# A change to a kernel

A Trainium2 kernel in raw Bass. Each change is traced through the code before it is run; then its result is given, and at the end why.

## The inputs

The reference program's inputs, by name, type and shape:

~~~text
x: float32 [8, 256, 256]
ctx_768: float32 [8, 256, 192]
g_xattn: float32 [2]
g_ffn: float32 [2]
L0_xattn_q_w: float32 [256, 256]
L0_xattn_q_b: float32 [256]
L0_xattn_kv_w: float32 [192, 512]
L0_xattn_kv_b: float32 [512]
L0_xattn_proj_w: float32 [256, 256]
L0_xattn_proj_b: float32 [256]
L0_ffn_gate_w: float32 [8, 256]
L0_ffn_correction_bias: float32 [8]
L0_ffn_Wg: float32 [8, 256, 128]
L0_ffn_Wu: float32 [8, 256, 128]
L0_ffn_Wd: float32 [8, 128, 256]
L0_ffn_Wg_s: float32 [256, 128]
L0_ffn_Wu_s: float32 [256, 128]
L0_ffn_Wd_s: float32 [128, 256]
L1_xattn_Wq: float32 [256, 256]
L1_xattn_bq: float32 [256]
L1_xattn_Wk: float32 [192, 256]
L1_xattn_bk: float32 [256]
L1_xattn_Wv: float32 [192, 256]
L1_xattn_bv: float32 [256]
L1_xattn_Wo: float32 [256, 256]
L1_xattn_bo: float32 [256]
L1_ffn_Wr: float32 [256, 8]
L1_ffn_br: float32 [8]
L1_ffn_W1: float32 [8, 256, 1024]
L1_ffn_b1: float32 [8, 1024]
L1_ffn_W2: float32 [8, 1024, 256]
L1_ffn_b2: float32 [8, 256]
~~~

## The kernel

This version passes the check below. Parts that the changes do not touch are left out, as marked.

~~~python
from collections import defaultdict, namedtuple
from contextlib import ExitStack
import concourse.bass as bass
from concourse import mybir
F32 = mybir.dt.float32
F32R = mybir.dt.float32r
I32 = mybir.dt.int32
BF16 = mybir.dt.bfloat16
U32 = mybir.dt.uint32
ALU = mybir.AluOpType
ACT = mybir.ActivationFunctionType
AX = mybir.AxisListType.X
P = 128
LOG_P = 7
NB, S, D = 8, 256, 256
CTX = 192
H, HD = 16, 16
TT = S // P
NT = NB * TT
KC = D // P
E0, I0 = 8, 128
NG, TKG, TOPK0 = 4, 2, 4
E1, H1, TOPK1 = 8, 1024, 2
JH = H1 // P
SLOTS = 256
BT = SLOTS // P
BLOCKS = NB * S * TOPK1 // SLOTS + E1 - 1
COLS = BLOCKS * BT
PICKS = TOPK1 * NT
# ... lines 30 to 38 left out
PAIRS = H // 2
CROWS = CTX // 2
# ... lines 41 to 43 left out
SETS = 3
# ... lines 45 to 48 left out
def layer_of(u):
    return u // NB
# ... lines 51 to 54 left out
def make_plan():
    at = defaultdict(list)
# ... lines 57 to 97 left out
    for b in range(NB):
# ... lines 99 to 101 left out
        at[g - 6].append(("reload", b))
        at[g].append(("pick_z", b))
        at[g + 2].append(("stats", ("finish", b)))
        at[g + 4].append(("normal", ("finish", b)))
        at[g + 6].append(("turn", ("finish", b)))
        at[g + 8].append(("logits1", b))
# ... lines 108 to 113 stand in the diff
PLAN = make_plan()
SLOTS_IN_ALL = max(PLAN) // 2 + 3
NORMS = [n for g in sorted(PLAN) for stage, n in PLAN[g] if stage == "stats"]
NORM_NO = {n: i for i, n in enumerate(NORMS)}
XN_NO = {n: i for i, n in enumerate(n for n in NORMS if n[0] != "finish")}
# ... lines 119 to 133 left out
def bank_release(stage, n):
    if stage == "turn":
        return "xnT_ready", NORM_NO[n] + 1
    return {
        "gate_turn": ("gate_wT_ready", 1), "spread_nan": ("keep_ready", 1),
        "mean_v": ("mean_ready", 1), "mean_turn": ("mean_ready", 2), "mean_project": ("zalt_ready", 1),
    }.get(stage) or {
        "ctx": ("ctxT_ready", n + 1), "kprod": ("k_lo", n + 1), "qprod": ("q_lo", n + 1),
        "vprod": ("v_ready", n + 1), "out_bias": ("obias_ready", 2 * n + 2),
        "bias_turn": ("biasT_ready", n + 1), "bias1": ("x_done", n + 1),
        "shift_turn": ("shiftT_ready", n + 1), "turn_values": ("normal_done", n + 1),
        "attn_turn": ("attnT_ready", n + 1), "project": ("z_ready", n - NB + 1) if layer_of(n) else ("x0_ready", n + 1),
        "route0": ("sig_exp", n + 1), "gate_up": ("h_ready", n + 1), "down0": ("x_acc", n + 1),
        "logits1": ("logits_ready", n + 1),
    }[stage]
def share_banks():
    bank_of, uses = {}, []
# ... lines 151 to 157 stand in the diff
            uses.append((stage, n))
    return bank_of
BANK_OF = share_banks()
def build(nc, a, out):
    es = ExitStack()
    first = ExitStack()
    sem = Semaphores(*[es.enter_context(nc.semaphore(name)) for name in SEMAPHORES])
    by_name = dict(zip(SEMAPHORES, sem))
    def sb(name, shape, dt=F32):
        return es.enter_context(nc.sbuf_tensor(name, shape, dt))
    def sba(name, shape, dt=F32):
        return first.enter_context(nc.sbuf_tensor(name, shape, dt))
    qk_dram = [nc.dram_tensor(f"qk_{l}", (NB, 4, D, S), F32).ap() for l in range(2)]
    max_dram = [nc.dram_tensor(f"max_{l}", (NB, 3 * H * TT, P), F32).ap() for l in range(2)]
    ctxT_dram = nc.dram_tensor("ctx_t", (NB, 2, CROWS, S), F32).ap()
# ... lines 173 to 175 left out
    by_query = es.enter_context(nc.psum_tensor("by_query", [P, 2, 512], F32))
    by_key = es.enter_context(nc.psum_tensor("by_key", [P, 2, 512], F32))
    value_bank = es.enter_context(nc.psum_tensor("value_bank", [P, 512], F32))
    banks = [es.enter_context(nc.psum_tensor(f"bank{i}", [P, 512], F32)) for i in range(3)]
    up_bank = [by_query[:, 0, :], by_query[:, 1, :], by_key[:, 0, :], by_key[:, 1, :]]
    turn_bank, down_bank = [value_bank, banks[0]], [banks[1], banks[2]]
# ... lines 182 to 188 left out
    before = sb("before", [P, 8, 8])
    after = sb("after", [P, 8, 8])
    keep_row = sb("keep_row", [P, 1], I32)
    mask = sb("mask", [P, NT, E1], BF16)
    picks = sb("picks", [P, TOPK1, NT, E1])
    tri = sb("tri", [P, P], BF16)
    ones_bf = sb("ones_bf", [P, P], BF16)
    steps = sb("steps", [P, E1, NB * S // SLOTS])
    block_no = sb("block_no", [P, BLOCKS, E1])
    column_row = sb("column_row", [P, COLS])
    place_row = sb("place_row", [P, P])
    expert_row = sb("expert_row", [P, E1])
    part_no = sb("part_no", [P, 1])
    spare_row = sb("spare_row", [P, 1])
# ... lines 203 to 213 stand in the diff
    ob = [sba(f"ob{l}", [P, D]) for l in range(2)]
    w_gate0 = sba("w_gate0", [P, KC, N0, I0])
    w_up0 = sba("w_up0", [P, KC, N0, I0])
# ... lines 217 to 224 stand in the diff
    ctxT = [sba(f"ctxT{i}", [CROWS, 2, S]) for i in range(3)]
    split = [(sba(f"hi{i}", [P, KC, S], F32R), sba(f"lo{i}", [P, KC, S], F32R)) for i in range(2)]
    rowmax = [sba(f"rowmax{i}", [P, H, TT]) for i in range(2)]
    shift = sba("shift", [P, 3, H * TT])
    shiftT = sba("shiftT", [3 * H * TT, P])
# ... lines 230 to 235 left out
    attnT = sba("attnT", [P, KC, S])
    summed = sba("summed", [P, TT, D])
    nan_sum = sba("nan_sum", [P, NB, 2, KC])
    ctx_sum = sba("ctx_sum", [CROWS, 2, NB])
# ... lines 240 to 261 left out
    b1 = sb("b1", [E1, H1])
    cnt = sb("cnt", [P, 6, E1])
    over = sb("over", [P, E1, NB * S // SLOTS])
    cum = sb("cum", [P, E1, E1])
    slots_all = sb("slots_all", [P, NT, E1])
    slots_pick = sb("slots_pick", [P, TOPK1, NT, E1])
    slot_f = sb("slot_f", [P, PICKS])
    slot_i = sb("slot_i", [P, 3, PICKS], I32)
    place_tile = sb("place_tile", [P, 2, PICKS])
    at_place = sb("at_place", [P, PICKS, P], BF16)
    in_tile = sb("in_tile", [P, PICKS, COLS])
    in_tile_no = sb("in_tile_no", [P, PICKS, 2, COLS], BF16)
    ended = sb("ended", [P, BLOCKS, E1])
    block_e = sb("block_e", [P, BLOCKS])
    block_i = sb("block_i", [P, BLOCKS], I32)
    onehot = sb("onehot", [P, BLOCKS, E1])
    onehotT = sb("onehotT", [P, BLOCKS])
# ... lines 279 to 281 left out
    w1_raw = [sb(f"w1_{i}", [P, KC, H1]) for i in range(2)]
    w2_raw = [sb(f"w2_{i}", [P, JH, D]) for i in range(2)]
# ... lines 284 to 291 left out
    rows_in = (sem.rows_in0, sem.rows_in1, sem.rows_in2, sem.rows_in3)
    w1_in, w2_in = (sem.w1_in0, sem.w1_in1), (sem.w2_in0, sem.w2_in1)
# ... lines 294 to 315 left out
    def everything_is_stored(engine):
        engine.wait_ge(sem.counted, NB)
        engine.wait_ge(sem.weights1_done, NB)
        engine.wait_ge(sem.exp1_done, NB)
        for stored in rows_out:
            engine.wait_ge(stored, 32)
        engine.wait_ge(sem.x_out, 16 * NB)
        engine.wait_ge(sem.pad_out, 32)
    block = es.enter_context(nc.Block())
    @block.sync
    def _(sp):
# ... lines 327 to 408 left out
        def load_stacks(u):
            l, b, i = layer_of(u), batch_of(u), u % SETS
            sp.wait_ge(sem.ones_filled, min(u + 1, SETS))
            if u >= SETS:
                sp.wait_ge(sem.qk2_done, PAIRS * (u - SETS + 1))
            sp.wait_ge(sem.k_out, 32 * (u + 1))
            for blk in range(PARTS):
                src = qk_dram[l][b, 2 + blk % 2].rearrange("(h two d) s -> two d h s", two=2, d=HD)
                for side in range(2):
                    o = HALF * side + blk * HD
                    sp.dma_start(stack_k[i][o:o + HD, :, :].bitcast(F32), src[side]).then_inc(k_in[i], 16)
            sp.wait_ge(sem.q_out, 32 * (u + 1))
            for blk in range(PARTS):
                src = qk_dram[l][b, blk // 2].rearrange("(h two d) s -> two d h s", two=2, d=HD)
                for side in range(2):
                    o = HALF * side + blk * HD
                    sp.dma_start(stack_q[i][o:o + HD, :, :].bitcast(F32), src[side]).then_inc(q_in[i], 16)
        def place_shift(u):
# ... lines 427 to 431 left out
            for side in range(2):
                o = HALF * side + FULL
                sp.dma_start(stack_q[u % SETS][o:o + 2, :, :].bitcast(F32), src[side]).then_inc(sem.shift_in, 16)
# ... lines 435 to 448 left out
        def store_z(u):
            if layer_of(u) and batch_of(u) < KEPT_FROM:
# ... lines 451 to 453 left out
        def reload(b):
# ... lines 455 to 458 left out
            if b < KEPT_FROM:
                sp.wait_ge(sem.z_out, 16 * (b + 1))
                sp.dma_start(z_rows[b % 4], z_dram[b].rearrange("(t p) d -> p t d", p=P)).then_inc(z_in[b % 4], 16)
            sp.dma_start(alt_row[b % 4], zalt_dram[b].partition_broadcast(P)).then_inc(z_in[b % 4], 16)
# ... lines 463 to 468 stand in the diff
                         wide_rows[b % 4]).then_inc(rows_out[b % 4], 16)
        sp.dma_start(g_raw[:, 0:2], a["g_xattn"].partition_broadcast(P)).then_inc(sem.gates_in, 16)
        sp.dma_start(g_raw[:, 2:4], a["g_ffn"].partition_broadcast(P)).then_inc(sem.gates_in, 16)
        load_x(0)
# ... lines 473 to 479 stand in the diff
                load_lower(u, p + 1)
# ... lines 481 to 501 stand in the diff
        def open_bank(stage, n):
            no, freed = BANK_OF[stage, n]
            if freed:
                pe.wait_ge(by_name[freed[0]], freed[1])
            return banks[no]
        def ctx(u):
            if layer_of(u):
                return
            bank = open_bank("ctx", u)
            pe.wait_ge(ctx_in[u % 2], 16 * (u // 2 + 1))
            for k in range(2):
                for t in range(TT):
                    o = k * S + t * P
                    tr = pe.transpose(bank[0:CROWS, o:o + P], ctx_tok[u % 2][:, t, k * CROWS:(k + 1) * CROWS], ident[:, :])
# ... lines 516 to 521 left out
        def kprod(u):
# ... lines 523 to 526 left out
            for mt in range(KC):
                for k in range(2):
                    mm = pe.matmul(bank[:, mt * S:mt * S + S], wkv[l][:, k, mt * P:mt * P + P], c[:, k, :],
                                   start=k == 0, stop=k == 1)
            mm.then_inc(sem.k_mm, 1)
        def vprod(u):
            l, c = layer_of(u), ctxT[u % 3]
            bank = open_bank("vprod", u)
            for kt in range(2):
                for k in range(2):
                    mm = pe.matmul(bank[:, kt * D:kt * D + D], c[:, k, kt * P:kt * P + P], wkv[l][:, k, D:2 * D],
                                   start=k == 0, stop=k == 1)
            mm.then_inc(sem.v_mm, 1)
        def out_bias(l):
            bank = open_bank("out_bias", l)
            pe.wait_ge(sem.wq_ready, l + 1)
            for k in range(KC):
                mm = pe.matmul(bank[:, 0:D], vb[l][:, k:k + 1].broadcast_to([P, P]), wo[l][:, k, :], start=k == 0,
                               stop=k == 1)
            mm.then_inc(sem.obias_mm, 1)
# ... lines 547 to 556 left out
        def qprod(u):
            l, no = layer_of(u), NORM_NO["query", u]
            bank = open_bank("qprod", u)
            pe.wait_ge(sem.xnT_ready, no + 1)
            for mt in range(KC):
                for k in range(KC):
                    mm = pe.matmul(bank[:, mt * S:mt * S + S], wq[l][:, k, mt * P:mt * P + P], turned_of(("query", u))[:, k, :],
                                   start=k == 0, stop=k == 1)
            mm.then_inc(sem.q_mm, 1)
        def scores_by_query(u, p):
            i, sq, sk = PAIRS * u + p, stack_q[u % SETS], stack_k[u % SETS]
            if p == 0:
                pe.wait_ge(k_in[u % SETS], 32 * PARTS * (u // SETS + 1))
                pe.wait_ge(q_in[u % SETS], 32 * PARTS * (u // SETS + 1))
            if i:
                pe.wait_ge(sem.max_done, i)
            for t in range(TT):
                for side in range(2):
                    rows = slice(HALF * side, HALF * side + FULL)
                    mm = pe.matmul(by_query[:, side, t * S:t * S + S], sq[rows, p, t * P:t * P + P], sk[rows, p, :],
                                   start=True, stop=True)
            mm.then_inc(sem.qk1_done, 1)
# ... lines 579 to 583 left out
        def scores_by_key(u, p):
# ... lines 585 to 587 left out
            if i > PAIRS * NB:
                pe.wait_ge(sem.clip_done, i - PAIRS * NB)
            elif i:
                pe.wait_ge(sem.exp_done, i)
            for kt in range(2):
                for side in range(2):
                    rows = slice(HALF * side, HALF * side + ROWS)
                    mm = pe.matmul(by_key[:, side, kt * S:kt * S + S], sk[rows, p, kt * P:kt * P + P], sq[rows, p, :],
                                   start=True, stop=True)
            mm.then_inc(sem.qk2_done, 1)
        def weigh_values(u, j):
# ... lines 599 to 605 left out
            for kt in range(2):
                for c in range(4):
                    mm = pe.matmul(value_bank[32 * c:32 * c + 32, o:o + S], values[u % 2][:, kt, 4 * j + c, :],
# ... lines 609 to 626 left out
        def project(u):
            bank = open_bank("project", u)
            pe.wait_ge(sem.attnT_ready, u + 1)
            for t in range(TT):
                for k in range(KC):
                    mm = pe.matmul(bank[:, t * D:t * D + D], attnT[:, k, t * P:t * P + P], wo[layer_of(u)][:, k, :],
# ... lines 633 to 640 left out
        def route0(b):
            no = NORM_NO["ffn0", b]
# ... lines 643 to 645 left out
            for t in range(TT):
                for k in range(KC):
                    mm = pe.matmul(bank[:, t * E0:t * E0 + E0], turned_of(("ffn0", b))[:, k, t * P:t * P + P], gate_wT[:, k, :],
                                   start=k == 0, stop=k == 1)
            mm.then_inc(sem.routed0, 1)
        def gate_up(i):
            b, n = divmod(i, N0)
            e, no = (n - 1 if n else E0), NORM_NO["ffn0", b]
            bank = open_bank("gate_up", i)
            pe.wait_ge(sem.xnT_ready, no + 1)
            for half, w in enumerate((w_gate0, w_up0)):
                for k in range(KC):
                    mm = pe.matmul(bank[:, half * S:half * S + S], w[:, k, e, :], turned_of(("ffn0", b))[:, k, :],
                                   start=k == 0, stop=k == 1)
            mm.then_inc(sem.gu_done, 1)
        def down0(i):
# ... lines 662 to 665 left out
            for t in range(TT):
                mm = pe.matmul(bank[:, t * D:t * D + D], hidden0[i % 6][:, t * P:t * P + P], w_down0[:, e, :],
                               start=True, stop=True)
            mm.then_inc(sem.y_done, 1)
# ... lines 670 to 673 left out
        def mean_v(_):
            bank = open_bank("mean_v", 0)
            pe.wait_ge(sem.ctxT_ready, NB)
            for k in range(2):
                mm = pe.matmul(bank[0:NB, 0:D], ctx_sum[:, k, :], wkv[1][:, k, D:2 * D], start=k == 0, stop=k == 1)
            mm.then_inc(sem.mean_mm, 1)
# ... lines 680 to 685 left out
        def mean_project(_):
            bank = open_bank("mean_project", 0)
            pe.wait_ge(sem.mean_ready, 2)
            for k in range(KC):
                mm = pe.matmul(bank[0:NB, 0:D], vmT[:, k, :], wo[1][:, k, :], start=k == 0, stop=k == 1)
            mm.then_inc(sem.mean_mm, 1)
        def logits1(b):
            no = NORM_NO["finish", b]
            bank = open_bank("logits1", b)
            pe.wait_ge(sem.router_in, 32)
            pe.wait_ge(sem.xnT_ready, no + 1)
            for t in range(TT):
                for k in range(KC):
                    mm = pe.matmul(bank[:, t * E1:t * E1 + E1], turned_of(("finish", b))[:, k, t * P:t * P + P], wr[:, k, :],
                                   start=k == 0, stop=k == 1)
            mm.then_inc(sem.logits_mm, 1)
        def count1(b):
            counts = by_query[:, 0, :]
            if b == 0:
                pe.wait_ge(sem.max_done, PAIRS * UNITS)
            pe.wait_ge(sem.mask_ready, b + 1)
            for t in range(TT * b, TT * b + TT):
# ... lines 708 to 714 left out
                mm = pe.matmul(counts[:, NT * E1:NT * E1 + E1], ones_bf[:, :], mask[:, t, :],
                               start=False, stop=t == NT - 1, skip_group_check=True)
            mm.then_inc(sem.counted, 1)
# ... lines 718 to 723 left out
        def bias1(b):
# ... lines 725 to 727 left out
            for t in range(TT):
                mm = pe.matmul(bank[:, t * D:t * D + D], wT[:, t * P:t * P + P], b2[:, :], start=True, stop=True)
            mm.then_inc(sem.bias1_mm, 1)
        stages = {"ctx": ctx, "kprod": kprod, "vprod": vprod, "turn": turn, "qprod": qprod, "out_bias": out_bias,
# ... lines 732 to 735 left out
                  "logits1": logits1, "count1": count1}
        pe.wait_ge(sem.const, 1)
        for g in range(SLOTS_IN_ALL):
            v, q = divmod(g - base(0), PAIRS)
            if 0 <= v < UNITS:
                scores_by_query(v, q)
            for stage, n in PLAN[2 * g]:
                if stage in stages:
                    stages[stage](n)
            u, p = divmod(g - base(0) - LAG, PAIRS)
            if 0 <= u < UNITS:
                scores_by_key(u, p)
            u, p = divmod(g - base(0) - LAG - 2, PAIRS)
            if 0 <= u < UNITS and p % 2 == 0:
                weigh_values(u, p // 2)
# ... lines 751 to 762 stand in the diff
                pe.wait_ge(sem.at_place_ready, i // (PICKS // 4) + 1)
# ... lines 764 to 769 stand in the diff
            pe.wait_ge(rows_in[i % 4], 32 * (i // 4 + 1))
            for k in range(KC):
                for t in range(BT):
                    o = k * SLOTS + t * P
                    tr = pe.transpose(turn_bank[i % 2][:, o:o + P], xs_in[i % 4][:, t, k * P:k * P + P], ident[:, :])
            tr.then_inc(sem.xs_turned, 1)
        def up(i):
            (h1, l1), (xh, xl) = w1_split[i % 2], xs_split[i % 3]
            pe.wait_ge(sem.xs_lo, i + 1)
            pe.wait_ge(sem.w1_lo, i + 1)
            for pair in range(JH // 2):
# ... lines 781 to 784 left out
                for half in range(2):
                    j = 2 * pair + half
                    products = [(wt, xt, k) for k in range(KC) for wt, xt in ((h1, xh), (h1, xl), (l1, xh))]
                    for n, (wt, xt, k) in enumerate(products):
                        mm = pe.matmul(up_bank[pair][:, half * SLOTS:half * SLOTS + SLOTS], wt[:, k, j * P:j * P + P],
                                       xt[:, k, :], start=n == 0, stop=n == len(products) - 1)
                mm.then_inc(sem.up_mm, 1)
        def down(i):
# ... lines 793 to 797 left out
            pe.wait_ge(sem.w2_lo, i + 1)
            for j in range(JH):
                if j % 2 == 0:
                    pe.wait_ge(sem.h_lo, 4 * i + j // 2 + 1)
                for t in range(BT):
                    for n, (ht, wt) in enumerate(((hh, h2), (hh, l2), (hl, h2))):
                        mm = pe.matmul(bank[:, t * D:t * D + D], ht[:, j, t * P:t * P + P], wt[:, j, :],
                                       start=j == 0 and t == 0 and n == 0, stop=j == JH - 1 and n == 2,
                                       skip_group_check=True)
            mm.then_inc(sem.down_mm, 1)
# ... lines 808 to 817 left out
    def _(ac):
        def ctx(u):
# ... lines 820 to 865 left out
        def normal(norm):
            kind, n = norm
            no = NORM_NO[norm]
# ... lines 869 to 880 left out
            ac.wait_ge(sem.rstd, no + 1)
# ... lines 882 to 885 left out
        def turn(norm):
            no = NORM_NO[norm]
# ... lines 888 to 897 left out
            ac.wait_ge(sem.turned, no + 1)
# ... lines 899 to 906 left out
        def exponentials(u, p):
# ... lines 908 to 910 left out
            if layer_of(u):
                ac.wait_ge(sem.clip_done, i - PAIRS * NB + 1)
# ... lines 913 to 950 left out
        def soft1(b):
# ... lines 952 to 956 left out
        stages = {"ctx": ctx, "kprod": kprod, "qprod": qprod, "vprod": vprod, "mean_v": mean_v, "normal": normal,
                  "turn": turn, "shift_turn": shift_turn, "bias_turn": bias_turn, "take": take, "attn_turn": attn_turn, "gate_turn": gate_turn, "route0": route0, "gate_up": gate_up,
                  "mean_turn": mean_turn, "soft1": soft1}
        for g in range(SLOTS_IN_ALL):
            for stage, n in PLAN[2 * g - 1] + PLAN[2 * g]:
                if stage in stages:
                    stages[stage](n)
# ... lines 964 to 972 stand in the diff
        def split_w1(i):
            if i >= 2:
                ac.wait_ge(sem.up_mm, 4 * (i - 1))
            ac.wait_ge(w1_in[i % 2], 16 * (i // 2 + 1))
            ac.activation(w1_split[i % 2][0][:, :, :], w1_raw[i % 2][:, :, :], ACT.Copy).then_inc(sem.w1_hi, 1)
        def split_w2(i):
            if i >= 2:
                ac.wait_ge(sem.down_mm, i - 1)
            ac.wait_ge(w2_in[i % 2], 16 * (i // 2 + 1))
            ac.activation(w2_split[i % 2][0][:, :, :], w2_raw[i % 2][:, :, :], ACT.Copy).then_inc(sem.w2_hi, 1)
# ... lines 983 to 1026 left out
    def _(dv):
# ... lines 1028 to 1033 left out
        def stats(norm):
            no = NORM_NO[norm]
            s, m, _ = norm_small[no % 3]
            x_ready(dv, *norm)
            b = norm[1] % NB
            if no >= 3:
                dv.wait_ge(sem.norm_done, no - 2)
# ... lines 1041 to 1043 left out
            dv.wait_ge(sem.stats_done, no + 1)
# ... lines 1045 to 1047 left out
        def out_bias(l):
# ... lines 1049 to 1052 left out
            dv.scalar_tensor_tensor(ob[l][:, :], banks[BANK_OF["out_bias", l][0]][:, 0:D], tg[:, l:l + 1], ob[l][:, :],
                                    ALU.mult, ALU.add).then_inc(sem.obias_ready, 1)
# ... lines 1055 to 1191 left out
        def gate_up(i):
# ... lines 1193 to 1196 left out
            dv.scalar_tensor_tensor(tmp[:, :], th[:, :], 1.0, bank[:, 0:S], ALU.add, ALU.mult).then_inc(sem.half_done, 1)
# ... lines 1198 to 1216 left out
        def any_nan(_):
# ... lines 1218 to 1221 left out
            dv.tensor_reduce(flag[:, 0:1], nan_sum[:, :, :, :].rearrange("p b w m -> p (b w m)"), AX, ALU.add).then_inc(
                sem.flag_chain, 1)
            dv.wait_ge(sem.flag_chain, 2)
            dv.tensor_tensor(flag[:, 1:2], flag[:, 0:1], flag[:, 0:1], ALU.is_equal).then_inc(sem.flag_ready, 1)
        def spread_nan(_):
# ... lines 1227 to 1230 left out
            dv.tensor_scalar(keep_row[:, :], zero_row[:, 0:1], flag[:, 2:3], None, ALU.add).then_inc(sem.keep_ready, 1)
        def mean_project(_):
            dv.wait_ge(sem.mean_mm, 3)
            dv.scalar_tensor_tensor(zalt, banks[BANK_OF["mean_project", 0][0]][0:NB, 0:D], tg[0:NB, 1:2], ob[1][0:NB, :],
                                    ALU.mult, ALU.add).then_inc(sem.zalt_ready, 1)
        def pick_z(b):
# ... lines 1237 to 1243 left out
            if b == NB - 1:
                dv.wait_ge(sem.x_acc, N0 * (b + 1))
                dv.wait_ge(sem.z_picked, b + 1)
                dv.tensor_tensor(x_tiles(b), x_tiles(b), z_rows[b % 4], ALU.add).then_inc(sem.x_final, 1)
        def bias1(b):
            dv.wait_ge(sem.norm_done, NORM_NO["finish", b] + 1)
            dv.wait_ge(sem.bias1_mm, b + 1)
            dv.tensor_tensor(x_tiles(b), banks[BANK_OF["bias1", b][0]][:, :].rearrange("p (t d) -> p t d", t=TT), x_tiles(b),
                             ALU.add).then_inc(sem.x_done, 1)
        def logits1(b):
# ... lines 1254 to 1259 left out
            dv.tensor_tensor(lg, banks[BANK_OF["logits1", b][0]][:, 0:TT * E1].rearrange("p (t e) -> p t e", t=TT),
                             br[:, :].unsqueeze(1).broadcast_to([P, TT, E1]), ALU.add).then_inc(sem.logits_ready, 1)
            dv.wait_ge(sem.logits_ready, b + 1)
            rank_of(lg, r1[:, 1, :, :], E1)
            dv.tensor_scalar(mask[:, tiles, :], r1[:, 1, :, :], TOPK1 - 0.5, None, ALU.is_lt).then_inc(sem.mask_ready, 1)
# ... lines 1265 to 1271 left out
            link(dv.tensor_tensor(r1[:, 2, :, :], r1[:, 2, :, :], r1[:, 3, :, :], ALU.add))
            linked()
            dv.tensor_tensor(r1[:, 2, :, :], r1[:, 2, :, :], r1[:, 7, :, 0:1].broadcast_to([P, TT, E1]),
                             ALU.subtract).then_inc(sem.soft_ready, 1)
        def weights1(b):
            r1, tiles = route1[b % 2], slice(TT * b, TT * b + TT)
            dv.wait_ge(sem.exp1_done, b + 1)
            link(dv.tensor_reduce(r1[:, 7, :, 1], r1[:, 3, :, :], AX, ALU.add))
            linked()
            link(dv.reciprocal(r1[:, 7, :, 2], r1[:, 7, :, 1]))
            linked()
            link(dv.tensor_scalar(r1[:, 7, :, 3], r1[:, 7, :, 2], tg[:, 3:4], None, ALU.mult))
            linked()
            link(dv.tensor_tensor(r1[:, 4, :, :], r1[:, 3, :, :], r1[:, 7, :, 3:4].broadcast_to([P, TT, E1]), ALU.mult))
# ... lines 1286 to 1291 stand in the diff
            op.then_inc(sem.ones_filled, 1)
        fill_ones(0)
        dv.wait_ge(attn_w_in[0], ATTN_W)
        dv.tensor_scalar(qkb[0][:, 0, :], qkb[0][:, 0, :], QSCALE, None, ALU.mult)
        dv.tensor_scalar(wq[0][:, :, :], wq[0][:, :, :], QSCALE, None, ALU.mult).then_inc(sem.wq_ready, 1)
        for v in values:
            dv.memset(v[:, :, :, HD:2 * HD], 1.0)
        dv.wait_ge(sem.const, 1)
# ... lines 1300 to 1306 stand in the diff
                    stages[stage](n)
            if g == base(0) - 2:
                for i in range(1, SETS):
                    fill_ones(i)
            v, q = divmod(g - base(0), PAIRS)
            if 0 <= v < UNITS:
                maxima(v, q)
                if q == PAIRS - 1:
                    shifts(v)
            for stage, n in PLAN[2 * g]:
                if stage in stages:
                    stages[stage](n)
            u, p = divmod(g - base(0) - LAG, PAIRS)
            if NB <= u < UNITS:
                clip(u, p)
            if g == base(NB) - 20:
# ... lines 1323 to 1386 stand in the diff
        tabled()
        table(dv.scalar_tensor_tensor(tok[:, 2, :], down_bank[0][:, COLS:2 * COLS], -1.0, tok[:, 1, :], ALU.add, ALU.add))
        tabled()
        dv.tensor_tensor(token_i[:, :], tok[:, 2, :], tok[:, 0, :], ALU.add).then_inc(sem.tokens_ready, 1)
        def split_w1(i):
            dv.wait_ge(sem.w1_hi, i + 1)
            dv.tensor_tensor(w1_split[i % 2][1][:, :, :], w1_raw[i % 2][:, :, :],
                             w1_split[i % 2][0][:, :, :].bitcast(F32), ALU.subtract).then_inc(sem.w1_lo, 1)
        def split_w2(i):
            dv.wait_ge(sem.w2_hi, i + 1)
            dv.tensor_tensor(w2_split[i % 2][1][:, :, :], w2_raw[i % 2][:, :, :],
                             w2_split[i % 2][0][:, :, :].bitcast(F32), ALU.subtract).then_inc(sem.w2_lo, 1)
        def split_rows(i):
# ... lines 1400 to 1405 left out
            dv.tensor_tensor(own[i % 4][:, 0, :, :], xs_in[i % 4][:, :, D:WIDE],
                             onehot[:, i:i + 1, :].broadcast_to([P, BT, E1]), ALU.mult).then_inc(sem.own_chain, 1)
            dv.wait_ge(sem.own_chain, i + 1)
            dv.tensor_reduce(own[i % 4][:, 1, :, 0], own[i % 4][:, 0, :, :], AX, ALU.add).then_inc(sem.own_ready, 1)
        def hidden(i):
# ... lines 1411 to 1413 left out
            for pair in range(JH // 2):
                n = 4 * i + pair
                part = slice(2 * pair, 2 * pair + 2)
                dv.wait_ge(sem.relu_done, n + 1)
                dv.tensor_copy(hh[:, part, :], relu[pair]).then_inc(sem.h_hi, 1)
# ... lines 1419 to 1424 stand in the diff
        split_w2(0)
        split_w1(1)
        hidden(0)
        for i in range(BLOCKS):
            if i + 2 < BLOCKS:
                split_rows(i + 2)
            if i + 1 < BLOCKS:
                hidden(i + 1)
            if i + 2 < BLOCKS:
                split_w1(i + 2)
            if i + 1 < BLOCKS:
                split_w2(i + 1)
    @block.gpsimd
    def _(po):
        made = [0]
        def made_const(op):
            made[0] += 1
            op.then_inc(sem.ident_ready, 1)
            po.wait_ge(sem.ident_ready, made[0])
# ... lines 1444 to 1448 left out
        made_const(po.affine_select(out=ident[:, :], in_=ident[:, :], compare_op=ALU.not_equal, fill=1.0, base=0,
                                    pattern=[[-1, P]], channel_multiplier=1))
# ... lines 1451 to 1471 left out
        def chained(op):
            roots[0] += 1
            op.then_inc(sem.rstd_chain, 1)
            po.wait_ge(sem.rstd_chain, roots[0])
        def stats(norm):
            no = NORM_NO[norm]
            _, m, r = norm_small[no % 3]
            if no >= 3:
                po.wait_ge(sem.norm_done, no - 2)
            po.wait_ge(sem.moments, no + 1)
# ... lines 1482 to 1488 left out
            po.tensor_tensor(r[:, 4, :], r[:, 5, :], r[:, 3, :], ALU.mult).then_inc(sem.rstd, 1)
        def add_out_bias(u):
            if layer_of(u):
                return
            po.wait_ge(sem.norm_done, NORM_NO["query", u] + 1)
            po.wait_ge(sem.obias_ready, 2)
            po.tensor_tensor(x_tiles(u), x_tiles(u), ob[0][:, :].unsqueeze(1).broadcast_to([P, TT, D]),
                             ALU.add).then_inc(sem.x_plus, 1)
        def pick_z(b):
            if b == NB - 1:
                return
            po.wait_ge(sem.x_acc, N0 * (b + 1))
            po.wait_ge(sem.z_picked, b + 1)
            po.tensor_tensor(x_tiles(b), x_tiles(b), z_rows[b % 4], ALU.add).then_inc(sem.x_final, 1)
        stages = {"stats": stats, "vprod": add_out_bias, "pick_z": pick_z}
        for f in range(2 * SLOTS_IN_ALL):
            for stage, n in PLAN[f - 1]:
# ... lines 1506 to 1514 stand in the diff
                po.wait_ge(sem.xs_turned, i - 3)
                po.wait_ge(sem.own_chain, i - 3)
            for t in range(BT):
                po.indirect_dma_start(xs_in[i % 4][:, t, :], None, xn1_dram[:, :], bass.IndirectOffsetOnAxis(
                    ap=token_i[:, BT * i + t:BT * i + t + 1].bitcast(U32), axis=0)).then_inc(rows_in[i % 4], 16)
        for i in range(4):
            gather(i)
        for i in range(BLOCKS):
            if i + 4 < BLOCKS:
                gather(i + 4)
            po.wait_ge(sem.y_ready, i + 1)
            for t in range(BT):
                n = BT * i + t
                if n:
                    po.wait_ge(sem.added, 16 * n)
                po.indirect_dma_start(out[:, :], bass.IndirectOffsetOnAxis(
                    ap=token_i[:, n:n + 1].bitcast(U32), axis=0), ysb[i % 3][:, t, :], None,
                    compute_op=ALU.add).then_inc(sem.added, 16)
# ... lines 1533 to 1547 left out
~~~

## The check

Each version is built for the chip and then run in the instruction-level simulator with its race detector on. The run must end, and the outputs must be finite and agree with the reference within bounds. A version can fail by a data race, a semaphore race, a deadlock, NaN or inf, wrong values, a read of memory that it has not written, or a refusal by the build. The simulator fills memory that was never written with NaN and refuses most reads of bytes that still belong to an earlier tile. The race detector takes semaphore waits and drains, with what follows from them, as order. Queue order serves between TensorE's matmuls and transposes, except in the row-tile case below; on another engine it does not order a compute instruction's write after an earlier compute instruction's read, whatever the distance. It also counts as data races, when nothing orders them, two engines on one PSUM bank and 32-partition quadrant, reads included; two matmuls from different row tiles of one tiling mode into one bank and quadrant; and two Pool instructions in which different Q7 cores both read or both write the same 16 partitions, the cores being counted from each operand's start partition. A wait on an engine's compute instruction covers its earlier compute instructions. Most reads of SBUF or PSUM bytes last written under another tensor's name are refused, padding included.

## Change 1, to the kernel above

~~~diff
--- before.py
+++ after.py
@@ -108,6 +108,8 @@
         at[g + 9].append(("soft1", b))
         at[max(g + 10, 2 * base(UNITS) + 1 + b)].append(("count1", b))
         at[g + 11].append(("weights1", b))
+        if b == NB - 1:
+            at[g + 12].append(("tables", 0))
         at[g + 13].append(("bias_turn", b))
         at[g + 15].append(("bias1", b))
     return at
@@ -151,7 +153,7 @@
     for g in sorted(PLAN):
         for stage, n in PLAN[g]:
             if stage in ("load", "stack", "stats", "normal", "take", "groups0", "ranks0", "weights0", "any_nan",
-                         "reload", "pick_z", "soft1", "count1", "weights1") or (stage == "ctx" and layer_of(n)):
+                         "reload", "pick_z", "soft1", "count1", "weights1", "tables") or (stage == "ctx" and layer_of(n)):
                 continue
             i = len(uses)
             bank_of[stage, n] = (i % 3, bank_release(*uses[i - 3]) if i >= 3 else None)
@@ -203,11 +205,13 @@
     tile_start = sb("tile_start", [P, TOPK1 * NT])
     row_no = sb("row_no", [P, 1])
     b2 = sb("b2", [E1, D])
+    wq = [sba(f"wq{l}", [P, KC, D]) for l in range(2)]
+    wkv = [sba(f"wkv{l}", [CROWS, 2, 2 * D]) for l in range(2)]
+    stack_q = [sba(f"stack_q{i}", [P, PAIRS, S], F32R) for i in range(SETS)]
+    stack_k = [sba(f"stack_k{i}", [P, PAIRS, S], F32R) for i in range(SETS)]
     norm_small = [(sba(f"stats{i}", [P, TT, 6]), sba(f"moments{i}", [P, TT, 2]), sba(f"rstd{i}", [P, 6, TT]))
                   for i in range(3)]
     ctx_tok = [sba(f"ctx_tok{i}", [P, TT, CTX]) for i in range(2)]
-    wq = [sba(f"wq{l}", [P, KC, D]) for l in range(2)]
-    wkv = [sba(f"wkv{l}", [CROWS, 2, 2 * D]) for l in range(2)]
     wo = [sba(f"wo{l}", [P, KC, D]) for l in range(2)]
     qkb = [sba(f"qkb{l}", [P, 2, KC]) for l in range(2)]
     vb = [sba(f"vb{l}", [P, KC]) for l in range(2)]
@@ -217,8 +221,6 @@
     w_down0 = sba("w_down0", [P, N0, D])
     gate_wT = sba("gate_wT", [P, KC, E0])
     corr = sba("corr", [P, E0])
-    stack_q = [sba(f"stack_q{i}", [P, PAIRS, S], F32R) for i in range(SETS)]
-    stack_k = [sba(f"stack_k{i}", [P, PAIRS, S], F32R) for i in range(SETS)]
     values = [sba(f"values{i}", [P, 2, H, 2 * HD]) for i in range(2)]
     xn = [sba(f"xn{i}", [P, TT, D]) for i in range(2)]
     xnT = [sba(f"xnT{i}", [P, KC, S]) for i in range(3)]
@@ -463,6 +465,24 @@
         def store_x(b):
             sp.wait_ge(sem.x_done, b + 1)
             sp.dma_start(out[b * S:b * S + S, :].rearrange("(t p) d -> p t d", p=P), x_tiles(b)).then_inc(sem.x_out, 16)
+        def load_w1(i):
+            no = sp.value_load(block_i[0:1, i:i + 1], min_val=0, max_val=E1 - 1)
+            if i >= 2:
+                sp.wait_ge(sem.w1_lo, i - 1)
+            sp.dma_start(w1_raw[i % 2][:, :, :], a["L1_ffn_W1"][bass.ds(no, 1)].rearrange("e (k p) n -> p (e k) n", p=P)
+                         ).then_inc(w1_in[i % 2], 16)
+        def load_w2(i):
+            no = sp.value_load(block_i[0:1, i:i + 1], min_val=0, max_val=E1 - 1)
+            if i >= 2:
+                sp.wait_ge(sem.w2_lo, i - 1)
+            sp.dma_start(w2_raw[i % 2][:, :, :], a["L1_ffn_W2"][bass.ds(no, 1)].rearrange("e (j p) n -> p (e j) n", p=P)
+                         ).then_inc(w2_in[i % 2], 16)
+        def first_weights(_):
+            sp.wait_ge(sem.counted, NB)
+            sp.dma_start(b1[:, :], a["L1_ffn_b1"]).then_inc(sem.biases_in, 16)
+            sp.wait_ge(sem.block_ready, 1)
+            for i in range(2):
+                load_w1(i)
         def store_rows(b):
             sp.wait_ge(sem.weights1_done, b + 1)
             sp.dma_start(xn1_dram[b * S:b * S + S, :].rearrange("(t p) d -> p t d", p=P),
@@ -473,7 +493,7 @@
         load_ctx(0)
         stages = {"load": load, "ctx": context, "kprod": store_keys, "qprod": store_queries, "stack": load_stacks,
                   "shift_turn": place_shift, "mean_project": store_alternative, "project": store_z, "reload": reload,
-                  "weights1": store_rows, "bias1": store_x}
+                  "weights1": store_rows, "bias1": store_x, "tables": first_weights}
         for g in range(SLOTS_IN_ALL):
             u, p = divmod(g - base(0) - LAG, PAIRS)
             if NB <= u < UNITS and 1 <= p < PAIRS - 1:
@@ -481,21 +501,11 @@
             for stage, n in PLAN[2 * g - 3] + PLAN[2 * g - 2]:
                 if stage in stages:
                     stages[stage](n)
-        everything_is_stored(sp)
-        sp.dma_start(b1[:, :], a["L1_ffn_b1"]).then_inc(sem.biases_in, 16)
+        sp.wait_ge(rows_in[0], 32)
         for i in range(BLOCKS):
-            sp.wait_ge(sem.block_ready, 1)
-            no = sp.value_load(block_i[0:1, i:i + 1], min_val=0, max_val=E1 - 1)
             if i >= 2:
-                sp.wait_ge(sem.w1_lo, i - 1)
-            sp.dma_start(w1_raw[i % 2][:, :, :], a["L1_ffn_W1"][bass.ds(no, 1)].rearrange("e (k p) n -> p (e k) n", p=P)
-                         ).then_inc(w1_in[i % 2], 16)
-            if i == 0:
-                sp.wait_ge(rows_in[0], 32)
-            if i >= 2:
-                sp.wait_ge(sem.w2_lo, i - 1)
-            sp.dma_start(w2_raw[i % 2][:, :, :], a["L1_ffn_W2"][bass.ds(no, 1)].rearrange("e (j p) n -> p (e j) n", p=P)
-                         ).then_inc(w2_in[i % 2], 16)
+                load_w1(i)
+            load_w2(i)
         sp.wait_ge(sem.added, 16 * COLS)
     @block.tensor
     def _(pe):
@@ -751,12 +761,6 @@
             for stage, n in PLAN[2 * g + 1]:
                 if stage in stages:
                     stages[stage](n)
-        pe.wait_ge(sem.biases_in, 16)
-        pe.wait_ge(sem.onehotT_ready, 1)
-        for j in range(JH):
-            mm = pe.matmul(down_bank[1][:, j * BLOCKS:j * BLOCKS + BLOCKS], b1[:, j * P:j * P + P], onehotT[0:E1, :],
-                           start=True, stop=True)
-        mm.then_inc(sem.b1_mm, 1)
         pe.wait_ge(sem.tile_no, 2)
         for i in range(PICKS):
             if i % (PICKS // 4) == 0:
@@ -764,6 +768,13 @@
             mm = pe.matmul(down_bank[0][:, 0:2 * COLS], at_place[:, i, :], in_tile_no[:, i, :, :].rearrange("p a b -> p (a b)"),
                            start=i == 0, stop=i == PICKS - 1)
         mm.then_inc(sem.tokens_mm, 1)
+        pe.wait_ge(sem.x_done, NB)
+        pe.wait_ge(sem.biases_in, 16)
+        pe.wait_ge(sem.onehotT_ready, 1)
+        for j in range(JH):
+            mm = pe.matmul(down_bank[1][:, j * BLOCKS:j * BLOCKS + BLOCKS], b1[:, j * P:j * P + P], onehotT[0:E1, :],
+                           start=True, stop=True)
+        mm.then_inc(sem.b1_mm, 1)
         def turn_rows(i):
             if i >= 2:
                 pe.wait_ge(sem.xs_lo, i - 1)
@@ -964,9 +975,9 @@
             u, p = divmod(g - base(0) - LAG, PAIRS)
             if 0 <= u < UNITS:
                 exponentials(u, p)
-        everything_is_stored(ac)
         ac.wait_ge(sem.in_tile_ready, 1)
         ac.activation(in_tile_no[:, :, 1, :], in_tile[:, :, :], ACT.Copy, scale=row_no[:, 0:1]).then_inc(sem.tile_no, 1)
+        everything_is_stored(ac)
         ac.wait_ge(sem.b1_mm, 1)
         ac.activation(b1_all[:, :, :].rearrange("p j b -> p (j b)"), down_bank[1][:, 0:JH * BLOCKS], ACT.Copy).then_inc(
             sem.b1_ready, 1)
@@ -1286,6 +1297,68 @@
             linked()
             dv.tensor_tensor(wide_rows[b % 4][:, :, D:WIDE], r1[:, 4, :, :], mask[:, tiles, :], ALU.mult).then_inc(
                 sem.weights1_done, 1)
+        chain = [0]
+        def c(i):
+            return cnt[:, i, :]
+        def table(op):
+            chain[0] += 1
+            op.then_inc(sem.table_chain, 1)
+        def tabled():
+            dv.wait_ge(sem.table_chain, chain[0])
+        def tables(_):
+            dv.wait_ge(sem.counted, NB)
+            table(dv.tensor_copy(c(0), by_query[:, 0, NT * E1:NT * E1 + E1]))
+            tabled()
+            table(dv.tensor_tensor(over[:, :, :], c(0).unsqueeze(2).broadcast_to([P, E1, NB * S // SLOTS]), steps[:, :, :],
+                                   ALU.is_gt))
+            tabled()
+            table(dv.tensor_reduce(c(1), over[:, :, :], AX, ALU.add))
+            tabled()
+            table(dv.tensor_tensor(cum[:, :, :], before[:, :, :], c(1).unsqueeze(1).broadcast_to([P, E1, E1]), ALU.mult))
+            tabled()
+            table(dv.tensor_reduce(c(2), cum[:, :, :], AX, ALU.add))
+            tabled()
+            table(dv.tensor_scalar(c(4), c(2), float(SLOTS), None, ALU.mult))
+            table(dv.tensor_tensor(c(3), c(2), c(1), ALU.add))
+            tabled()
+            table(dv.tensor_tensor(ended[:, :, :], block_no[:, :, :], c(3).unsqueeze(1).broadcast_to([P, BLOCKS, E1]),
+                                   ALU.is_ge))
+            tabled()
+            table(dv.tensor_reduce(block_e[:, :], ended[:, :, :], AX, ALU.add))
+            tabled()
+            table(dv.tensor_scalar(block_e[:, :], block_e[:, :], E1 - 1.0, None, ALU.min))
+            tabled()
+            dv.tensor_copy(block_i[:, :], block_e[:, :]).then_inc(sem.block_ready, 1)
+            dv.tensor_scalar(onehotT[:, :], block_e[:, :], part_no[:, 0:1], None, ALU.is_equal).then_inc(sem.onehotT_ready, 1)
+            table(dv.tensor_tensor(slots_all[:, :, :], by_query[:, 0, 0:NT * E1].rearrange("p (t e) -> p t e", e=E1),
+                                   c(4).unsqueeze(1).broadcast_to([P, NT, E1]), ALU.add))
+            tabled()
+            table(dv.tensor_tensor(slots_pick[:, :, :, :], picks[:, :, :, :],
+                                   slots_all[:, :, :].unsqueeze(1).broadcast_to([P, TOPK1, NT, E1]), ALU.mult))
+            tabled()
+            table(dv.tensor_reduce(slot_f[:, :], slots_pick[:, :, :, :].rearrange("p r t e -> p (r t) e"), AX, ALU.add))
+            tabled()
+            table(dv.tensor_copy(slot_i[:, 0, :], slot_f[:, :]))
+            tabled()
+            table(dv.tensor_scalar(slot_i[:, 1, :], slot_i[:, 0, :], P - 1, None, ALU.bitwise_and))
+            table(dv.tensor_scalar(slot_i[:, 2, :], slot_i[:, 0, :], LOG_P, None, ALU.logical_shift_right))
+            tabled()
+            table(dv.tensor_copy(place_tile[:, :, :], slot_i[:, 1:3, :]))
+            tabled()
+            dv.tensor_tensor(in_tile[:, :, :], place_tile[:, 1, :].unsqueeze(2).broadcast_to([P, PICKS, COLS]),
+                             column_row[:, :].unsqueeze(1).broadcast_to([P, PICKS, COLS]), ALU.is_equal).then_inc(
+                sem.in_tile_ready, 1)
+            dv.wait_ge(sem.in_tile_ready, 1)
+            dv.tensor_tensor(in_tile_no[:, :, 0, :], in_tile[:, :, :], tile_start[:, :].unsqueeze(2).broadcast_to(
+                [P, PICKS, COLS]), ALU.mult).then_inc(sem.tile_no, 1)
+            quarter = PICKS // 4
+            for q in range(4):
+                part = slice(q * quarter, (q + 1) * quarter)
+                dv.tensor_tensor(at_place[:, part, :], place_tile[:, 0, part].unsqueeze(2).broadcast_to([P, quarter, P]),
+                                 place_row[:, :].unsqueeze(1).broadcast_to([P, quarter, P]), ALU.is_equal).then_inc(
+                    sem.at_place_ready, 1)
+            table(dv.tensor_tensor(onehot[:, :, :], expert_row[:, :].unsqueeze(1).broadcast_to([P, BLOCKS, E1]),
+                                   block_e[:, :].unsqueeze(2).broadcast_to([P, BLOCKS, E1]), ALU.is_equal))
         def fill_ones(i):
             for side in range(2):
                 op = dv.memset(stack_k[i][HALF * side + 32:HALF * side + 64, :, :].bitcast(F32), 1.0)
@@ -1300,7 +1373,7 @@
         stages = {"stats": stats, "kprod": kprod, "qprod": qprod, "out_bias": out_bias, "bias1": bias1,
                   "turn_values": turn_values, "project": project, "route0": route0, "groups0": groups0, "ranks0": ranks0,
                   "weights0": weights0, "gate_up": gate_up, "down0": down0, "any_nan": any_nan, "spread_nan": spread_nan,
-                  "mean_project": mean_project, "pick_z": pick_z, "logits1": logits1, "weights1": weights1}
+                  "mean_project": mean_project, "pick_z": pick_z, "logits1": logits1, "weights1": weights1, "tables": tables}
         for g in range(SLOTS_IN_ALL):
             for stage, n in PLAN[2 * g - 1]:
                 if stage in stages:
@@ -1323,64 +1396,6 @@
                 dv.wait_ge(attn_w_in[1], ATTN_W)
                 dv.tensor_scalar(qkb[1][:, 0, :], qkb[1][:, 0, :], QSCALE, None, ALU.mult)
                 dv.tensor_scalar(wq[1][:, :, :], wq[1][:, :, :], QSCALE, None, ALU.mult).then_inc(sem.wq_ready, 1)
-        everything_is_stored(dv)
-        chain = [0]
-        def c(i):
-            return cnt[:, i, :]
-        def table(op):
-            chain[0] += 1
-            op.then_inc(sem.table_chain, 1)
-        def tabled():
-            dv.wait_ge(sem.table_chain, chain[0])
-        table(dv.tensor_copy(c(0), by_query[:, 0, NT * E1:NT * E1 + E1]))
-        tabled()
-        table(dv.tensor_tensor(over[:, :, :], c(0).unsqueeze(2).broadcast_to([P, E1, NB * S // SLOTS]), steps[:, :, :],
-                               ALU.is_gt))
-        tabled()
-        table(dv.tensor_reduce(c(1), over[:, :, :], AX, ALU.add))
-        tabled()
-        table(dv.tensor_tensor(cum[:, :, :], before[:, :, :], c(1).unsqueeze(1).broadcast_to([P, E1, E1]), ALU.mult))
-        tabled()
-        table(dv.tensor_reduce(c(2), cum[:, :, :], AX, ALU.add))
-        tabled()
-        table(dv.tensor_scalar(c(4), c(2), float(SLOTS), None, ALU.mult))
-        table(dv.tensor_tensor(c(3), c(2), c(1), ALU.add))
-        tabled()
-        table(dv.tensor_tensor(slots_all[:, :, :], by_query[:, 0, 0:NT * E1].rearrange("p (t e) -> p t e", e=E1),
-                               c(4).unsqueeze(1).broadcast_to([P, NT, E1]), ALU.add))
-        tabled()
-        table(dv.tensor_tensor(slots_pick[:, :, :, :], picks[:, :, :, :],
-                               slots_all[:, :, :].unsqueeze(1).broadcast_to([P, TOPK1, NT, E1]), ALU.mult))
-        tabled()
-        table(dv.tensor_reduce(slot_f[:, :], slots_pick[:, :, :, :].rearrange("p r t e -> p (r t) e"), AX, ALU.add))
-        tabled()
-        table(dv.tensor_copy(slot_i[:, 0, :], slot_f[:, :]))
-        tabled()
-        table(dv.tensor_scalar(slot_i[:, 1, :], slot_i[:, 0, :], P - 1, None, ALU.bitwise_and))
-        table(dv.tensor_scalar(slot_i[:, 2, :], slot_i[:, 0, :], LOG_P, None, ALU.logical_shift_right))
-        tabled()
-        table(dv.tensor_copy(place_tile[:, :, :], slot_i[:, 1:3, :]))
-        tabled()
-        dv.tensor_tensor(in_tile[:, :, :], place_tile[:, 1, :].unsqueeze(2).broadcast_to([P, PICKS, COLS]),
-                         column_row[:, :].unsqueeze(1).broadcast_to([P, PICKS, COLS]), ALU.is_equal).then_inc(
-            sem.in_tile_ready, 1)
-        table(dv.tensor_tensor(ended[:, :, :], block_no[:, :, :], c(3).unsqueeze(1).broadcast_to([P, BLOCKS, E1]),
-                               ALU.is_ge))
-        tabled()
-        table(dv.tensor_reduce(block_e[:, :], ended[:, :, :], AX, ALU.add))
-        tabled()
-        table(dv.tensor_scalar(block_e[:, :], block_e[:, :], E1 - 1.0, None, ALU.min))
-        tabled()
-        dv.tensor_copy(block_i[:, :], block_e[:, :]).then_inc(sem.block_ready, 1)
-        dv.tensor_scalar(onehotT[:, :], block_e[:, :], part_no[:, 0:1], None, ALU.is_equal).then_inc(sem.onehotT_ready, 1)
-        table(dv.tensor_tensor(onehot[:, :, :], expert_row[:, :].unsqueeze(1).broadcast_to([P, BLOCKS, E1]),
-                               block_e[:, :].unsqueeze(2).broadcast_to([P, BLOCKS, E1]), ALU.is_equal))
-        quarter = PICKS // 4
-        for q in range(4):
-            part = slice(q * quarter, (q + 1) * quarter)
-            dv.tensor_tensor(at_place[:, part, :], place_tile[:, 0, part].unsqueeze(2).broadcast_to([P, quarter, P]),
-                             place_row[:, :].unsqueeze(1).broadcast_to([P, quarter, P]), ALU.is_equal).then_inc(
-                sem.at_place_ready, 1)
         dv.wait_ge(sem.tokens_mm, 1)
         table(dv.tensor_scalar(tok[:, 0, :], down_bank[0][:, COLS:2 * COLS], 0.0, spare_row[:, 0:1], ALU.is_equal, ALU.mult))
         table(dv.tensor_copy(tok[:, 1, :], down_bank[0][:, 0:COLS]))
@@ -1419,6 +1434,7 @@
                 dv.wait_ge(sem.h_hi, n + 1)
                 dv.tensor_tensor(hl[:, part, :], relu[pair], hh[:, part, :].bitcast(F32), ALU.subtract).then_inc(sem.h_lo, 1)
         tabled()
+        everything_is_stored(dv)
         split_w1(0)
         split_rows(0)
         split_rows(1)
@@ -1506,9 +1522,6 @@
                 if stage in stages:
                     stages[stage](n)
         everything_is_stored(po)
-        po.wait_ge(sem.in_tile_ready, 1)
-        po.tensor_tensor(in_tile_no[:, :, 0, :], in_tile[:, :, :], tile_start[:, :].unsqueeze(2).broadcast_to(
-            [P, PICKS, COLS]), ALU.mult).then_inc(sem.tile_no, 1)
         po.wait_ge(sem.tokens_ready, 1)
         def gather(i):
             if i >= 4:
~~~

### Trace

1. The hunks, in order.
 - `make_plan`: adds `("tables", 0)` at `g + 12` of the last batch.
 - `share_banks`: adds "tables" to the stages that take no bank.
 - Allocation: `wq`, `wkv`, `stack_q`, `stack_k` move to the front of the `first` region.
 - sync: adds `load_w1`, `load_w2`, `first_weights` (`b1`, `block_i`, `w1_raw`; `counted`, `block_ready`, `biases_in`, `w1_in`). Its `everything_is_stored` goes, and `rows_in[0] >= 32` now stands ahead of all `w2_raw` loads.
 - tensor: the token matmuls (`banks[1]`) come before the b1 matmuls (`banks[2]`), with an `x_done` wait between them.
 - scalar: the `in_tile_no` half comes before `everything_is_stored(ac)`.
 - vector: the tables become a stage, the other `in_tile_no` half moves here, and `everything_is_stored(dv)` stands before `split_w1(0)`.
 - gpsimd: loses its `in_tile_no` multiply.

2. Plan and banks. Slot `g + 12` lies below `g + 15`, so `max(PLAN)` is unchanged. With "tables" in the skip list, `len(uses)` does not move, and `BANK_OF` is the same. Without that entry `bank_release("tables", 0)` would raise KeyError. Closed.

3. Which live tensors lie under the early table writes? `b1` and the tensors after it reuse the `first` region. Bytes per partition now at its front:
 - `wq` 2 x 2048 = 4096, `wkv` 2 x 4096 = 8192
 - `stack_q` 3 x 8192 = 24576, `stack_k` 24576
 - Sum: 61440.

 Late side, with BLOCKS = 16 + 7 = 23, COLS = 46, PICKS = 32: `b1` 4096, `cnt` 192, `over` 256, `cum` 256, `slots_all` 512, `slots_pick` 1024, `slot_f` 128, `slot_i` 384, `place_tile` 256, together 7104. `at_place` 8192 gives 15296. `in_tile` and `in_tile_no`, 5888 each, give 27072. `ended` 736, `block_e` 92, `block_i` 92, `onehot` 736, `onehotT` 92 give 28820. The three lines left out there plausibly hold `tok`, `token_i` and `b1_all`, about 1.5 KiB, so near 30.3 KB. `w1_raw` 2 x 8192 ends near 46.7 KB, and `w2_raw` near 63.1 KB. The end of the first stack and the start of the second are partly left out. On the printed lines, everything up to `w1_raw[1]` is inside 61440, with some 14 KB to spare. Only `w2_raw[1]` passes it.

4. Are those 61440 bytes dead at `counted >= 8`? `wq`, `wkv` and the stacks are read on TensorE by `qprod`, `kprod`, `vprod`, `mean_v` and both score stages. `count1(0)` waits `max_done, PAIRS * UNITS`, so every `scores_by_query` is over. The last `scores_by_key` feeds `weigh_values`, then `project`, then `z`, then `finish`, whose logits give the mask of `count1`; it is earlier in TensorE's program. A wait on an engine's compute instruction covers its earlier compute instructions. The DMA writes into the stacks were waited for by the scores (`k_in`, `q_in`, `shift_in`), and the vector scaling of `wq` is that engine's own earlier work, released by `wq_ready`. The first early writer of each kind is ordered: sync and vector wait `counted, NB`, and scalar waits `in_tile_ready`, which follows that wait.

5. `w2_raw[1]` touches bytes above 61440 (`norm_small`, `ctx_tok`). Its load follows `sp.wait_ge(rows_in[0], 32)`. Those increments come from `gather(0)`, which Pool issues after `everything_is_stored(po)` and `tokens_ready`. The removed sync wait is therefore carried for `w2_raw`. `w1_raw` is covered by step 4. Later vector writes (`w1_split`, `own`, `hh`) stand behind `everything_is_stored(dv)`, and `b1_all` behind the scalar one.

6. sync order. `first_weights` waits `counted, 8` and `block_ready, 1`. Can it block what produces them? `store_rows(7)` is at `g + 11`, before it; `store_x(7)` is at `g + 15`, after it, and nothing in the tables needs `x_out`. `tables` on vector stands after `weights1(7)` and needs only `counted`. TensorE's `count1(7)` at `g + 10` needs `mask_ready, 8`, from vector slot `g + 8`. If the `max(...)` pushed `count1(7)` past `g + 12`, TensorE would still meet only `bias_turn` and `bias1`, whose inputs are ready from `weights1` and scalar. No cycle shows. The final `g` values are in lines left out, but the last finish needs the last attention anyway.

7. Weight loop. Trip 0: `load_w2(0)`. Trip 1: `load_w2(1)`. Trip 2: `load_w1(2)` waits `w1_lo, 1`, then `load_w2(2)` waits `w2_lo, 1`. Trip 22: waits of 21 and 21. Vector's `split_w1(0)` waits `w1_hi, 1`, from scalar on `w1_in[0] >= 16`, already issued. `w1_in` gets one DMA per slot at a time. Each block now does two `value_load`s, 46 in place of 23; both read `block_i` after `block_ready`. A register limit is not stated in the Trainium skill.

8. Tables arithmetic. `c(4)` and `c(3)` are issued together, and `tabled()` covers both before `ended` and `slots_all`. `block_e` is clamped, waited for, then only read. `in_tile` is waited for through `in_tile_ready` before the vector multiply. `place_tile` is complete before `at_place`. The two `in_tile_no` halves are disjoint: [.., 0, ..] by vector, [.., 1, ..] by scalar. `tile_no` still totals 2. Vector takes fp32 inputs and a bf16 output in SBUF, which is legal. The later `table(...)` calls continue the same `chain` list, so the counts agree.

9. `by_query` bank 0 is read by vector while TensorE runs `bias_turn` and `bias1` in `banks[...]`, which are other banks. Its next writer is `up(0)`, behind `xs_lo`, which vector gives after the tables. Closed.

10. The sharp place: token matmuls write `banks[1]` after only `tile_no, 2` and `at_place_ready`. Formerly `biases_in` stood behind everything stored. Vector's share of both semaphores comes before its `bias1(7)`, so a `bias1(7)` in `banks[1]` would be a bank conflict. Scalar's `tile_no` comes after its whole stage loop, so its read for `bias_turn(7)` is covered. Which bank does `bias1(7)`, the last use, get? Counting uses: ctx 8, kprod, qprod, vprod, shift_turn, attn_turn, project 16 each (96), out_bias 2, turn 32, route0, logits1, bias_turn, bias1 8 each (32), gate_up and down0 72 each (144) with N0 = 9, and five singles. That is 319, plus the `turn_values` uses. A 512-column bank holds two groups of transposed values (2 x 256 columns), which suggests two per unit, 32 in all: 351 uses, last index 350, 350 mod 3 = 2. Then `bias1(7)` is in `banks[2]` and `bias_turn(7)` in `banks[1]`. With one or four per unit the last use would fall in `banks[1]`. The lines that fix this are left out.

11. With 32 the order is exact: `banks[1]` is released by scalar before its `tile_no`, and `banks[2]` by `pe.wait_ge(sem.x_done, NB)` directly ahead of the b1 matmuls. Vector's earlier read of `banks[1]`, if any, was released through `open_bank("bias_turn", 7)`. `banks[0]` and `value_bank` are first written by `turn_rows`, after `rows_in`, hence after everything stored.

12. b1 matmuls: `b1` is written by DMA under its own name and `biases_in >= 16` is waited for; `onehotT` likewise. `tok` reads `down_bank[0]` after `tokens_mm`, before any `down`.

13. Weighing. Overlay, semaphores and order close on the printed lines. The riskiest new access is the token matmul into `banks[1]` beside `bias1(7)`; it closes if that use has `banks[2]`, as the likely count and the `x_done` wait before the `banks[2]` matmuls fit. The remaining risks are that count, the hidden allocations and registers. The forecast is a pass; the chief alternative is a PSUM bank conflict.

Verdict before the run: it passes the check (chance of passing: 77 in 100).

### Result

The version passed the check. It also gave the right result on a Trainium2 chip.

## Why change 1 passed

A near version failed with a data race:

~~~text
PsumBankConflict: PSUM bank conflict (core 0): PE WRITE(bank2) and the earlier DVE READ(bank2) both use PSUM bank 7, partitions 0-31, and nothing orders them: the earlier instruction is DVE instruction #1305 and engine PE is only synchronized with DVE instructions through #1303.
Prior Instruction I-12842 : DVE TensorTensor wait:S[bias1_mm]>=8 out=[dt.float32@x_set+3584:[[4096, 128], [1, 512]]] in=[dt.float32@bank2_set:[[512, 128], [1, 512]], dt.float32@x_set+3584:[[4096, 128], [1, 512]]] op=AluOpType.add  update:S[x_done]++1
[cut]
~~~

From that version to this one:

~~~diff
--- before.py
+++ after.py
@@ -769,4 +769,5 @@
                            start=i == 0, stop=i == PICKS - 1)
         mm.then_inc(sem.tokens_mm, 1)
+        pe.wait_ge(sem.x_done, NB)
         pe.wait_ge(sem.biases_in, 16)
         pe.wait_ge(sem.onehotT_ready, 1)
~~~

The tightest spot is the pair of matmul groups that now run before everything is stored. The b1 matmuls write `down_bank[1]`, which is `banks[2]`, and vector's `bias1(7)` reads that bank.

In the kernel before the change, sync loaded `b1` only after `everything_is_stored(sp)`. That call waits `x_out` at 16 * NB, and each `store_x` waits `x_done`, so `biases_in` also told TensorE that vector had finished with the bank. Now `first_weights` loads `b1` after `counted`, and `onehotT_ready` comes from the `tables` stage. Neither waits for vector's `bias1(7)`, so neither orders its read.

`pe.wait_ge(sem.x_done, NB)` restores the order. The near version lacks only that line. Its message names `PE WRITE(bank2)` against DVE instruction #1305, the add waiting `S[bias1_mm]>=8` and updating `x_done`, with PE synchronized only through #1303. The prior pair member is exactly the increment the new wait needs. The PE instruction is not printed; likely it is the first b1 matmul.

The deciding rule is the check's: two engines on one PSUM bank and quadrant need an order. The Trainium skill's PSUM page states the same hazard as a hardware error. The token matmuls precede the wait safely because they use `banks[1]`, whose last reader, scalar for `bias_turn(7)`, likely precedes scalar's `tile_no` increment.

The trace in hindsight. The forecast was right. Steps 10 and 11 decided it: they found the bank hazard and named the `x_done` wait that closes it. No step that the forecast rests on proved false. Step 2's aside about a KeyError goes too far: `bank_release` is called only for the use three places earlier, and the last batch has only `bias_turn` and `bias1` as bank uses after `tables`, so the error would need a third use in lines left out; without the skip entry the sure effect is that the bank numbers of the later uses shift. Recounted: 319 uses plus 32 make 351, and index 350 mod 3 is 2; BLOCKS 23, COLS 46 and the 61440-byte front also hold. Step 10 guessed two `turn_values` uses per unit, since those plan lines are left out; the message's `bank2` for the add waiting `bias1_mm` at 8 confirms its result, `banks[2]`, though not the count itself. Step 3 guessed the hidden tensors and where the second region starts; the pass shows no conflict there but does not fix those addresses. The register doubt of step 7 is settled by the build and the chip run.

To carry over. When a load or table is moved ahead of a broad "everything is stored" wait, list each PSUM bank its consumers write and find the wait that now covers that bank's last reader on another engine, because the moved semaphore may have been carrying that order.
